# Rotation of the start-up transpose and projection stage over three PSUM banks

A Trainium2 kernel in raw Bass, reviewed for correctness before it was run.

## The reference

~~~python
import numpy as np
import jax
import jax.numpy as jnp
def _softmax(x, axis=-1):
    return jax.nn.softmax(x, axis=axis)
def _gelu(x):
    return jax.nn.gelu(x, approximate=True)
def _silu(x):
    return jax.nn.silu(x)
def _sigmoid(x):
    return jax.nn.sigmoid(x)
def _layernorm(x, axis=-1, eps=1e-5):
    m = jnp.mean(x, axis=axis, keepdims=True)
    v = jnp.var(x, axis=axis, keepdims=True)
    return (x - m) / jnp.sqrt(v + eps)
def _scatter_add(tgt, idx, src, axis=0):
    return tgt.at[idx].add(src)
def _segment_sum(src, seg, n):
    return jax.ops.segment_sum(src, seg, n)
kernel_name = 'mk_adj_preln_d1_adj_256_011546'
def setup_inputs(seed: int = 0):
    np.random.seed(seed)
    _w = jnp.asarray
    def _rec_inputs():
        import jax
        import jax.numpy as jnp
        _gk = jax.random.key(seed)
        x = -0.0005207 + 1.001 * jax.random.normal(jax.random.fold_in(_gk, 1), (8, 2048, 256), jnp.float32)
        _a = jax.random.bernoulli(jax.random.fold_in(_gk, 2), 0.00195312, (8, 2048, 2048))
        adj = _a.astype(jnp.int32)
        return x, adj
    x, adj = _rec_inputs()
    def _L0_gnn_setup():
        import jax, jax.numpy as jnp
        import numpy as np
        ALPHA = 0.2
        MASK_FILL = -9000000000000000.0
        key = jax.random.key(seed)
        k1, k2, k3, k4 = jax.random.split(key, 4)
        bs, N, fin, fout = (4, 2048, 256, 256)
        h = jax.random.normal(k1, (bs, N, fin), dtype=jnp.float32)
        attn_mask = jax.random.randint(k2, (bs, N, N), 0, 2, dtype=jnp.int32)
        W = jax.random.normal(k3, (fin, fout), dtype=jnp.float32) * 0.0884
        a = jax.random.normal(k4, (2 * fout, 1), dtype=jnp.float32) * 0.105
        return {'h': h, 'attn_mask': attn_mask, 'W': W, 'a': a}
    _L0_gnn_all = _L0_gnn_setup()
    _L0_gnn_in = {k: v for k, v in _L0_gnn_all.items() if k in ('W', 'a', )}
    del _L0_gnn_all
    return {
        "x": x,
        "adj": adj,
        "L0_gnn_W": _L0_gnn_in["W"],
        "L0_gnn_a": _L0_gnn_in["a"],
    }
def reference(x, adj, L0_gnn_W, L0_gnn_a):
    import jax
    import jax.numpy as jnp
    def _L0_gnn_ref(h, attn_mask, W, a):
        import jax, jax.numpy as jnp
        import numpy as np
        ALPHA = 0.2
        MASK_FILL = -9000000000000000.0
        fout = W.shape[1]
        Wh = jnp.einsum('bnf,fo->bno', h, W)
        a1 = a[:fout, 0]
        a2 = a[fout:, 0]
        f1 = Wh @ a1
        f2 = Wh @ a2
        e = f1[:, :, None] + f2[:, None, :]
        e = jnp.where(e >= 0, e, ALPHA * e)
        attention = jnp.where(attn_mask > 0, e, MASK_FILL)
        attention = jax.nn.softmax(attention, axis=1)
        h_prime = jnp.einsum('bij,bjo->bio', attention, Wh)
        return jax.nn.elu(h_prime)
    h = jnp.maximum(_layernorm(x, axis=-1), 0.0)
    x = x + _L0_gnn_ref(h, adj, L0_gnn_W, L0_gnn_a)
    return x
_drawn_inputs = setup_inputs
def setup_inputs(seed=0):
    import zlib
    import numpy as np
    out = dict(_drawn_inputs(seed))
    spreads = {}
    factors = {}
    for name, (base, spread) in spreads.items():
        noise = np.random.default_rng([zlib.crc32(name.encode()), seed]).standard_normal(out[name].shape)
        drawn = base * np.exp(spread * noise) if base else spread * noise
        out[name] = jnp.asarray(drawn.astype(out[name].dtype))
    for name, factor in factors.items():
        out[name] = (out[name] * factor).astype(out[name].dtype)
    return out
~~~

## The kernel before

This version passed the check below.

~~~python
from contextlib import ExitStack
from math import log
import concourse.bass as bass
from concourse import mybir
ALU = mybir.AluOpType
ACT = mybir.ActivationFunctionType
AX_X = mybir.AxisListType.X
F32 = mybir.dt.float32
F16 = mybir.dt.float16
BF16 = mybir.dt.bfloat16
I32 = mybir.dt.int32
ABSMAX = bass.bass_isa.ReduceOp.absmax
P = 128
ALPHA = 0.2
EPS = 1e-5
NOT_AN_EDGE = 2.0 ** 56
P_BITS = 14
W_TOP = 16.0
def graph_attention(nc, x, adj, W, a, out):
    B, N, F = x.shape
    FO = W.shape[1]
    C = N // P
    HALF = N // 2
    NB = HALF // P
    G = C // 2
    KC = F // P
    FW = FO + 2
    Q = N // 4
    R = 4
    RX = 4
    RY = 8
    assert F == FO == 256 and C == 16 and NB == 8 and G == 8
    with ExitStack() as ctx:
        def sb(name, shape, dt):
            return ctx.enter_context(nc.sbuf_tensor(name, shape, dt))
        def psum(name, shape, dt):
            return ctx.enter_context(nc.psum_tensor(name, shape, dt))
        def sem(name):
            return ctx.enter_context(nc.semaphore(name))
        raw = sb("raw", [P, 2, C, P], I32)
        neg = sb("neg", [P, 2, C, P], BF16)
        f1_row = sb("f1_row", [P, N], F32)
        f1_row_leaky = sb("f1_row_leaky", [P, N], F32)
        prob = sb("prob", [P, 2, N], F32)
        excess = sb("excess", [P, 2, Q], F32)
        direct = sb("direct", [P, 2, 2, HALF], F16)
        stored = sb("stored", [P, 2, G, 2, HALF], F16)
        wh = sb("wh", [P, C, FO], F32)
        v = sb("v", [P, C, 2, FO], F16)
        part = sb("part", [P, NB, FO], F32)
        z_direct = sb("z_direct", [P, NB, FO], F32)
        z_st = sb("z_st", [P, R, FO], F32)
        elu = sb("elu", [P, R, FO], F32)
        x_in = sb("x_in", [P, RX, F], F32)
        y = sb("y", [P, RY, FO], F32)
        xn = sb("xn", [P, 2, F], F32)
        h_t = sb("h_t", [P, 2, 2, KC, P], F16)
        f12 = sb("f12", [P, C, 2], F32)
        ident = sb("ident", [P, P], F32)
        ident_b = sb("ident_b", [P, P], BF16)
        w_flat, w_abs, a_flat, a_abs = (prob[:, 0, i * 512:(i + 1) * 512] for i in range(4))
        w_nat = w_flat.rearrange("p (k o) -> p k o", k=KC)
        a_row = a_flat.rearrange("p (s o) -> p s o", s=2)
        w_cat = prob[:, 1, 0:KC * FW].rearrange("p (k o) -> p k o", k=KC)
        w_hi = sb("w_hi", [P, KC, FW], F16)
        w_lo = sb("w_lo", [P, KC, FW], F16)
        tops = sb("tops", [P, 8], F32)
        stats = sb("stats", [P, 2, 6], F32)
        mv = sb("mv", [P, 2, 2], F32)
        var_eps = sb("var_eps", [P, 2], F32)
        rstd = sb("rstd", [P, 2], F32)
        offset = sb("offset", [P, 2], F32)
        minus_half = sb("minus_half", [P, 1], F32)
        top = sb("top", [P, 2, 2], F32)
        shift = sb("shift", [P, 2], F32)
        total = sb("total", [P, 2], F32)
        inv_total = sb("inv_total", [P, 2], F32)
        acc = psum("acc", [P, NB, FO], F32)
        acc_st = psum("acc_st", [P, 512], F32)
        tp = psum("tp", [P, 2, 512], F32)
        pre = psum("pre", [P, 512], F32)
        tp_b = [tp[:, h, :].bitcast(BF16) for h in range(2)]
        raw_in = [sem(f"raw_in{i}") for i in range(2)]
        x_in_s = [sem(f"x_in_s{i}") for i in range(RX)]
        x_res_in = [sem(f"x_res_in{i}") for i in range(RY)]
        y_out = [sem(f"y_out{i}") for i in range(RY)]
        w_in = sem("w_in")
        memset_done = sem("memset_done")
        ident_f = sem("ident_f")
        ident_ready = sem("ident_ready")
        const_ready = sem("const_ready")
        set_v = sem("set_v")
        w_max = sem("w_max")
        w_max_all = sem("w_max_all")
        w_ready = sem("w_ready")
        neg_ready = sem("neg_ready")
        tp_ready = sem("tp_ready")
        half_ready = sem("half_ready")
        row_scores = sem("row_scores")
        excess_ready = sem("excess_ready")
        last_scores = sem("last_scores")
        shift_ready = sem("shift_ready")
        prob_ready = sem("prob_ready")
        hi_direct = sem("hi_direct")
        hi_stored = sem("hi_stored")
        lo_direct = sem("lo_direct")
        lo_stored = sem("lo_stored")
        inv_ready = sem("inv_ready")
        v_hi = sem("v_hi")
        v_ready = sem("v_ready")
        direct_done = sem("direct_done")
        stored_done = sem("stored_done")
        part_ready = sem("part_ready")
        z_stored = sem("z_stored")
        z_direct_ready = sem("z_direct_ready")
        z_relu = sem("z_relu")
        z_exp = sem("z_exp")
        elu_ready = sem("elu_ready")
        y_ready = sem("y_ready")
        stats_s = sem("stats_s")
        mv_s = sem("mv_s")
        var_s = sem("var_s")
        rstd_s = sem("rstd_s")
        offset_s = sem("offset_s")
        xn_ready = sem("xn_ready")
        xt_ready = sem("xt_ready")
        ht_hi = sem("ht_hi")
        ht_ready = sem("ht_ready")
        wh_ps = sem("wh_ps")
        f_ready = sem("f_ready")
        wh_ready = sem("wh_ready")
        f1_piece = sem("f1_piece")
        f1_row_ready = sem("f1_row_ready")
        f1_leaky = sem("f1_leaky")
        passed_dve = sem("passed_dve")
        passed_sp = sem("passed_sp")
        k_out = tops[:, 5:6]
        k_f = tops[:, 6:7]
        LAST = B * C - 1
        def walk(eng, step):
            for j in range(-1, C):
                step(-1, j, -C + j)
            for j in range(C - 1):
                step(0, j, j)
            with eng.Fori(1, B - 1) as b:
                for j in range(-1, C - 1):
                    step(b, j, C + j)
            for j in range(-1, C):
                step(B - 1, j, LAST + 1 - C + j)
            for j in range(C):
                step(B, j, LAST + 1 + j)
        def chunk(s):
            return 0 <= s <= LAST
        def work_bank(c, s):
            return acc_st if s < 0 and c % 2 == 0 else pre
        def last_scores_to(b, j):
            return (C - 1) * (b if j >= 0 else b - 1) + j % C
        def stored_bank(q, s):
            return pre if s > LAST + 1 and q % 2 == 0 else acc_st
        def wait(eng, sem, count):
            if not isinstance(count, int) or count > 0:
                eng.wait_ge(sem, count)
        BEGUN = {**{q + 1: [q] for q in range(7)}, 8: [7, 8], 9: [9, 10], 10: [11], 11: [12, 13], 12: [14, 15]}
        def begun(j, s):
            return BEGUN.get(j, []) if s >= C else []
        def output_rows(b, i):
            r = (NB + i if i < NB else i - NB) * P
            return b - 1, slice(r, r + P)
        def h_prime(i):
            return z_st[:, i % R, :] if i < NB else z_direct[:, i - NB, :]
        block = ctx.enter_context(nc.Block())
        @block.sync
        def _(sp):
            sp.dma_start(w_nat, W.rearrange("(k p) o -> p k o", p=P)).then_inc(w_in, 16)
            sp.dma_start(a_flat,
                         a.rearrange("o one -> one o").to_broadcast([P, 2 * FO])).then_inc(w_in, 16)
            def step(b, j, s):
                t = C * b + j
                if chunk(s + 17):
                    wait(sp, xn_ready, t + 18 - RX)
                    c = j + 17
                    sp.dma_start(x_in[:, c % RX, :], x[b + c // C, c % C * P:(c % C + 1) * P, :]
                                 ).then_inc(x_in_s[c % RX], 16)
                if chunk(s + 2):
                    wait(sp, neg_ready, t + 1)
                    c = j + 2
                    sp.dma_start(raw[:, c % 2], adj[b + c // C].rearrange("(c p) j -> p c j", p=P)[
                        :, :, c % C * P:(c % C + 1) * P]).then_inc(raw_in[c % 2], 16)
                for i in begun(j, s):
                    sp.wait_ge(y_out[i % RY], 16 * (C // RY * (b - 1) + i // RY + 1))
                    sp.sem_inc(passed_sp, 1)
                    bo, rows = output_rows(b, i)
                    sp.dma_start(y[:, i % RY, :], x[bo, rows, :]).then_inc(x_res_in[i % RY], 16)
                for i in begun(j - 2, s):
                    sp.wait_ge(y_ready, C * (b - 1) + i + 1)
                    bo, rows = output_rows(b, i)
                    sp.dma_start(out[bo, rows, :], y[:, i % RY, :]).then_inc(y_out[i % RY], 16)
            for i in range(RY):
                sp.sem_inc(y_out[i], 16)
            walk(sp, step)
            for i in range(RY):
                sp.wait_ge(y_out[i], 16 * (C // RY * B + 1))
        @block.tensor
        def _(pe):
            def step(b, j, s):
                t = C * b + j
                def make_wh():
                    pe.wait_ge(ht_ready, t + 16)
                    if s == -15:
                        pe.wait_ge(w_ready, 1)
                    h = h_t[:, (j + 15) % 2]
                    terms = [(h_hilo, w, k) for h_hilo, w in ((0, w_hi), (0, w_lo), (1, w_hi)) for k in range(KC)]
                    for m, (part_h, w, k) in enumerate(terms):
                        last = nc.tensor.matmul(work_bank(j + 15, s)[:, 0:FW], h[:, part_h, k, :], w[:, k, :],
                                                start=(m == 0), stop=(m == len(terms) - 1))
                    last.then_inc(wh_ps, 1)
                def store_block():
                    ju = (j - 1) % C
                    q = ju % G
                    group = (ju // G + 1) % 2
                    pe.wait_ge(lo_stored, t - 1 - q)
                    if s > LAST + 2:
                        if ju >= 2:
                            pe.wait_ge(z_stored, G * (b - 1) + ju - 1)
                        else:
                            pe.wait_ge(part_ready, G * b)
                    elif s - 1 > G and s <= LAST + 1:
                        if 1 <= ju <= G:
                            pe.wait_ge(z_stored, G * (b + (j - 1) // C - 1) + ju)
                        elif ju == 0:
                            pe.wait_ge(part_ready, G * (b + (j - 1) // C))
                        else:
                            pe.wait_ge(part_ready, G * (b + (j - 1) // C) + ju - G)
                    bank = stored_bank(q, s)
                    for c in range(G):
                        p_st = stored[:, group, c]
                        v_c = v[:, group * G + c]
                        rows = slice(q * P, (q + 1) * P)
                        nc.tensor.matmul(bank[:, 0:FO], p_st[:, 0, rows], v_c[:, 0, :], start=(c == 0), stop=False)
                        nc.tensor.matmul(bank[:, 0:FO], p_st[:, 0, rows], v_c[:, 1, :], start=False, stop=False)
                        last = nc.tensor.matmul(bank[:, 0:FO], p_st[:, 1, rows], v_c[:, 0, :], start=False,
                                                stop=(c == G - 1))
                    last.then_inc(stored_done, 1)
                def spread_f1(piece):
                    for m in range(4):
                        last = nc.tensor.matmul(tp[:, piece % 2, m * P:(m + 1) * P],
                                                f12[:, 4 * piece + m, 0:1].to_broadcast([P, P]), ident[:],
                                                start=True, stop=True)
                    last.then_inc(f1_piece, 1)
                def transpose_h():
                    pe.wait_ge(xn_ready, t + 17)
                    wait(pe, wh_ready, t + 16 if s >= 0 else t + 15)
                    if s == -16:
                        pe.wait_ge(ident_f, 1)
                    for k in range(KC):
                        last = nc.tensor.transpose(work_bank(j + 16, s)[:, k * P:(k + 1) * P],
                                                   xn[:, j % 2, k * P:(k + 1) * P], ident[:])
                    last.then_inc(xt_ready, 1)
                if chunk(s + 16) and s < 0:
                    transpose_h()
                if j == 0 and chunk(s):
                    pe.wait_ge(f_ready, t + 12)
                    wait(pe, half_ready, 2 * t)
                    if s == 0:
                        pe.wait_ge(ident_f, 1)
                    spread_f1(0)
                    spread_f1(1)
                if chunk(s + 15) and j == 0:
                    make_wh()
                if j == 0 and chunk(s):
                    pe.wait_ge(f1_row_ready, 4 * b + 1)
                    spread_f1(2)
                if j == 0 and chunk(s):
                    pe.wait_ge(f_ready, t + 16)
                    pe.wait_ge(f1_row_ready, 4 * b + 2)
                    spread_f1(3)
                if chunk(s):
                    pe.wait_ge(neg_ready, t + 1)
                    if s == 0:
                        pe.wait_ge(ident_ready, 1)
                    for h in range(2):
                        wait(pe, half_ready, 2 * (t - 1) + h + 1)
                        if j == 0:
                            pe.wait_ge(f1_row_ready, 4 * b + 3 + h)
                        for m in range(NB):
                            last = nc.tensor.transpose(tp_b[h][:, m * P:(m + 1) * P], neg[:, j % 2, h * NB + m, :],
                                                       ident_b[:])
                        last.then_inc(tp_ready, 1)
                if G <= s - 1 <= LAST + G:
                    store_block()
                if chunk(s + 15) and j != 0:
                    make_wh()
                if chunk(s - 1):
                    ju = (j - 1) % C
                    pe.wait_ge(lo_direct, t)
                    pe.wait_ge(v_ready, t)
                    if ju == 0:
                        wait(pe, z_direct_ready, b + (j - 1) // C)
                    p_d = direct[:, ju % 2]
                    for m in range(NB):
                        rows = slice(m * P, (m + 1) * P)
                        nc.tensor.matmul(acc[:, m, :], p_d[:, 0, rows], v[:, ju, 0, :],
                                         start=(ju == 0 and m % 2 == 0), stop=False, skip_group_check=True)
                        nc.tensor.matmul(acc[:, m, :], p_d[:, 0, rows], v[:, ju, 1, :],
                                         start=False, stop=False, skip_group_check=True)
                        last = nc.tensor.matmul(acc[:, m, :], p_d[:, 1, rows], v[:, ju, 0, :],
                                                start=False, stop=(ju == C - 1), skip_group_check=True)
                    last.then_inc(direct_done, 1)
                if chunk(s + 16) and s >= 0:
                    transpose_h()
            walk(pe, step)
        @block.scalar
        def _(act):
            def step(b, j, s):
                t = C * b + j
                def take_f():
                    act.wait_ge(wh_ps, t + 16)
                    if s == -15:
                        act.wait_ge(w_ready, 1)
                    nc.scalar.activation(f12[:, (j + 15) % C, :], work_bank(j + 15, s)[:, FO:FW], ACT.Copy, scale=k_f
                                         ).then_inc(f_ready, 1)
                def split_h_high():
                    act.wait_ge(xt_ready, t + 17)
                    wait(act, wh_ps, t + 15)
                    nc.scalar.activation(h_t[:, j % 2, 0].rearrange("p k c -> p (k c)"), work_bank(j + 16, s)[:, 0:F],
                                         ACT.Relu).then_inc(ht_hi, 1)
                def keep_part():
                    if chunk(s - 1) and s - 1 >= G and (j - 1) % C >= G:
                        act.wait_ge(stored_done, t - G)
                        nc.scalar.activation(part[:, (j - 1) % G, :], acc_st[:, 0:FO], ACT.Copy, scale=k_out
                                             ).then_inc(part_ready, 1)
                def copy_f1(piece):
                    act.wait_ge(f1_piece, 4 * b + piece + 1)
                    nc.scalar.copy(f1_row[:, piece * 512:(piece + 1) * 512], tp[:, piece % 2, :]
                                   ).then_inc(f1_row_ready, 1)
                if j == 0 and chunk(s):
                    copy_f1(0)
                    copy_f1(1)
                    take_f()
                    copy_f1(2)
                    copy_f1(3)
                if chunk(s - 1):
                    ju = (j - 1) % C
                    act.wait_ge(inv_ready, t)
                    act.wait_ge(wh_ready, t)
                    if ju % G == 0:
                        wait(act, stored_done, t - 1 - G)
                    nc.scalar.activation(v[:, ju, 0, :], wh[:, ju, :], ACT.Copy, scale=inv_total[:, ju % 2:ju % 2 + 1]
                                         ).then_inc(v_hi, 1)
                for i in begun(j - 1, s):
                    if i >= R:
                        act.wait_ge(y_ready, C * (b - 1) + i - R + 1)
                    if i < NB:
                        act.wait_ge(z_stored, G * (b - 1) + i + 1)
                    nc.scalar.activation(elu[:, i % R, :], h_prime(i), ACT.Relu, scale=-1.0).then_inc(z_relu, 1)
                for i in begun(j - 1, s):
                    act.wait_ge(z_relu, C * (b - 1) + i + 1)
                    nc.scalar.activation(elu[:, i % R, :], elu[:, i % R, :], ACT.Exp, scale=-1.0).then_inc(z_exp, 1)
                if chunk(s + 16) and s < 0:
                    split_h_high()
                if chunk(s + 16) and s >= 0:
                    c = j % 2
                    act.wait_ge(offset_s, t + 17)
                    wait(act, xt_ready, t + 15)
                    nc.scalar.activation(xn[:, c, :], x_in[:, j % RX, :], ACT.Identity, scale=rstd[:, c:c + 1],
                                         bias=offset[:, c:c + 1]).then_inc(xn_ready, 1)
                if j == 1 and s >= C:
                    act.wait_ge(direct_done, C * b)
                    nc.scalar.activation(z_direct[:].rearrange("p m o -> p (m o)"),
                                         acc[:].rearrange("p m o -> p (m o)"),
                                         ACT.Copy, scale=k_out).then_inc(z_direct_ready, 1)
                if j == 0:
                    keep_part()
                if chunk(s + 1) and 0 <= j < C - 1:
                    if j == 0:
                        act.wait_ge(f1_row_ready, 4 * (b + 1))
                    act.wait_ge(f_ready, t + 2)
                    wait(act, last_scores, last_scores_to(b, j + 1) - 2)
                    nc.scalar.activation(excess[:, (j + 1) % 2, :], f1_row[:, N - Q:N], ACT.Relu, scale=ALPHA - 1.0,
                                         bias=f12[:, j + 1, 1:2]).then_inc(excess_ready, 1)
                if chunk(s):
                    act.wait_ge(half_ready, 2 * t + 2)
                    act.wait_ge(shift_ready, t + 1)
                    wait(act, inv_ready, t - 1)
                    nc.scalar.activation(prob[:, j % 2, :], prob[:, j % 2, :], ACT.Exp, scale=-1.0,
                                         bias=shift[:, j % 2:j % 2 + 1],
                                         accum_out=total[:, j % 2:j % 2 + 1]).then_inc(prob_ready, 1)
                if chunk(s + 15) and j != 0:
                    take_f()
                if chunk(s + 15):
                    act.wait_ge(wh_ps, t + 16)
                    wait(act, v_ready, t)
                    nc.scalar.activation(wh[:, (j + 15) % C, :], work_bank(j + 15, s)[:, 0:FO], ACT.Copy,
                                         scale=2.0 ** P_BITS).then_inc(wh_ready, 1)
                if j != 0:
                    keep_part()
                if chunk(s):
                    act.wait_ge(prob_ready, t + 1)
                    wait(act, direct_done, t - 1)
                    nc.scalar.copy(direct[:, j % 2, 0, :], prob[:, j % 2, 0:HALF]).then_inc(hi_direct, 1)
                if chunk(s + 16) and s >= 0:
                    split_h_high()
                if chunk(s):
                    if j % G == 0:
                        wait(act, stored_done, t - G)
                    nc.scalar.copy(stored[:, j % C // G, j % G, 0, :], prob[:, j % 2, HALF:N]).then_inc(hi_stored, 1)
            walk(act, step)
        @block.vector
        def _(dve):
            links = [0]
            def link(ins):
                links[0] += 1
                ins.then_inc(set_v, 1)
                dve.wait_ge(set_v, links[0])
            dve.wait_ge(w_in, 32)
            nc.vector.scalar_tensor_tensor(out=w_abs, in0=w_flat, scalar=-1.0, in1=w_flat, op0=ALU.mult,
                                           op1=ALU.max)
            link(nc.vector.scalar_tensor_tensor(out=a_abs, in0=a_flat, scalar=-1.0, in1=a_flat, op0=ALU.mult,
                                                op1=ALU.max))
            nc.vector.reduce_max(tops[:, 0:1], w_abs, AX_X).then_inc(w_max, 1)
            link(nc.vector.reduce_max(tops[:, 1:2], a_abs, AX_X))
            dve.wait_ge(w_max_all, 1)
            link(nc.vector.tensor_scalar(tops[:, 2:3], tops[:, 1:2], 1e-30, None, ALU.max))
            link(nc.vector.tensor_scalar(tops[:, 3:4], tops[:, 7:8], 1e-30, None, ALU.max))
            link(nc.vector.reciprocal(tops[:, 0:2], tops[:, 2:4]))
            link(nc.vector.tensor_scalar(tops[:, 4:5], tops[:, 1:2], W_TOP, None, ALU.mult))
            link(nc.vector.tensor_scalar(tops[:, 5:6], tops[:, 3:4], 2.0 ** -P_BITS / W_TOP, None, ALU.mult))
            link(nc.vector.tensor_scalar(tops[:, 6:7], tops[:, 3:4], tops[:, 2:3], None, ALU.mult))
            link(nc.vector.tensor_scalar(tops[:, 6:7], tops[:, 6:7], -1.0 / W_TOP, None, ALU.mult))
            link(nc.vector.tensor_scalar(a_flat, a_flat, tops[:, 0:1], None, ALU.mult))
            link(nc.vector.tensor_scalar(w_cat[:, :, 0:FO], w_nat, tops[:, 4:5], None, ALU.mult))
            for k in range(KC):
                for side in range(2):
                    link(nc.vector.tensor_tensor(w_abs[:, 0:FO], w_cat[:, k, 0:FO], a_row[:, side, :], ALU.mult))
                    link(nc.vector.reduce_sum(w_cat[:, k, FO + side:FO + side + 1], w_abs[:, 0:FO], AX_X))
            link(nc.vector.tensor_scalar(w_cat[:, :, FO + 1:FW], w_cat[:, :, FO + 1:FW], ALPHA - 1.0, None, ALU.mult))
            link(nc.vector.tensor_copy(w_hi[:], w_cat))
            nc.vector.tensor_tensor(w_lo[:], w_cat, w_hi[:], ALU.subtract).then_inc(w_ready, 1)
            def step(b, j, s):
                t = C * b + j
                def split_h():
                    dve.wait_ge(ht_hi, t + 16)
                    nc.vector.scalar_tensor_tensor(out=h_t[:, (j + 15) % 2, 1].rearrange("p k c -> p (k c)"),
                                                   in0=work_bank(j + 15, s)[:, 0:F],
                                                   scalar=0.0, in1=h_t[:, (j + 15) % 2, 0].rearrange("p k c -> p (k c)"),
                                                   op0=ALU.max, op1=ALU.subtract).then_inc(ht_ready, 1)
                def statistics():
                    c = (j + 17) % 2
                    dve.wait_ge(x_in_s[(j + 17) % RX], 16 * (C // RX * b + (j + 17) // RX + 1))
                    wait(dve, offset_s, t + 16)
                    nc.vector.bn_stats(stats[:, c, :], x_in[:, (j + 17) % RX, :]).then_inc(stats_s, 1)
                def aggregate():
                    c = (j + 17) % 2
                    dve.wait_ge(stats_s, t + 18)
                    dve.sem_inc(passed_dve, 1)
                    nc.vector.bn_aggr(mv[:, c, :], stats[:, c, :]).then_inc(mv_s, 1)
                def add_eps():
                    c = (j + 17) % 2
                    dve.wait_ge(mv_s, t + 18)
                    nc.vector.tensor_scalar(var_eps[:, c:c + 1], mv[:, c, 1:2], EPS, None, ALU.add).then_inc(var_s, 1)
                def make_offset():
                    c = j % 2
                    dve.wait_ge(rstd_s, t + 17)
                    wait(dve, xn_ready, t + 15)
                    nc.vector.tensor_scalar(offset[:, c:c + 1], mv[:, c, 0:1], rstd[:, c:c + 1], -1.0, ALU.mult,
                                            ALU.mult).then_inc(offset_s, 1)
                def normalise():
                    c = j % 2
                    dve.wait_ge(offset_s, t + 17)
                    wait(dve, xt_ready, t + 15)
                    nc.vector.tensor_scalar(xn[:, c, :], x_in[:, j % RX, :], rstd[:, c:c + 1], offset[:, c:c + 1],
                                            ALU.mult, ALU.add).then_inc(xn_ready, 1)
                def make_mask():
                    j1 = j + 1
                    dve.wait_ge(raw_in[j1 % 2], 16 * (C // 2 * b + j1 // 2 + 1))
                    wait(dve, tp_ready, 2 * t)
                    nc.vector.tensor_scalar(neg[:, j1 % 2], raw[:, j1 % 2], 0.0, NOT_AN_EDGE, ALU.is_le, ALU.mult
                                            ).then_inc(neg_ready, 1)
                def split_v():
                    ju = (j - 1) % C
                    dve.wait_ge(v_hi, t)
                    nc.vector.scalar_tensor_tensor(out=v[:, ju, 1, :], in0=wh[:, ju, :],
                                                   scalar=inv_total[:, ju % 2:ju % 2 + 1],
                                                   in1=v[:, ju, 0, :], op0=ALU.mult, op1=ALU.subtract
                                                   ).then_inc(v_ready, 1)
                def invert_sums():
                    ju = (j - 1) % 2
                    dve.wait_ge(prob_ready, t)
                    wait(dve, v_ready, t - 2)
                    nc.vector.reciprocal(inv_total[:, ju:ju + 1], total[:, ju:ju + 1]).then_inc(inv_ready, 1)
                if s < 0:
                    statistics()
                    if chunk(s + 16):
                        make_offset()
                    aggregate()
                    if chunk(s + 16):
                        normalise()
                    add_eps()
                    if chunk(s + 15):
                        split_h()
                if j == 0 and s >= 0:
                    if chunk(s + 16):
                        make_offset()
                    if chunk(s - 1):
                        invert_sums()
                    if chunk(s + 17):
                        statistics()
                    if chunk(s + 15):
                        split_h()
                    if chunk(s + 1):
                        make_mask()
                    if chunk(s + 17):
                        aggregate()
                    if chunk(s + 17):
                        add_eps()
                if chunk(s) and j == 0:
                    for piece, cols in ((1, slice(0, 1024)), (2, slice(1024, 1536)), (3, slice(1536, N))):
                        dve.wait_ge(f1_row_ready, 4 * b + piece + 1)
                        nc.vector.tensor_scalar(f1_row_leaky[:, cols], f1_row[:, cols], ALPHA, None, ALU.mult
                                                ).then_inc(f1_leaky, 1)
                if chunk(s):
                    if j == 0:
                        dve.wait_ge(f1_leaky, 3 * (b + 1))
                    wait(dve, lo_stored, t - 1)
                    rows = slice(0, N if j == 0 else N - Q)
                    nc.vector.scalar_tensor_tensor(out=prob[:, j % 2, rows], in0=f1_row[:, rows],
                                                   scalar=f12[:, j % C, 1:2], in1=f1_row_leaky[:, rows],
                                                   op0=ALU.subtract, op1=ALU.min).then_inc(row_scores, 1)
                if chunk(s - 1) and j == 0:
                    split_v()
                if chunk(s - 1) and j != 0:
                    invert_sums()
                if chunk(s + 16) and j != 0 and s >= 0:
                    make_offset()
                if chunk(s + 15) and j not in (0, 1) and s >= 0:
                    split_h()
                if chunk(s):
                    dve.wait_ge(row_scores, t + 1)
                    for h in range(2):
                        half = slice(h * HALF, (h + 1) * HALF)
                        dve.wait_ge(tp_ready, 2 * t + h + 1)
                        if h == 1 and j != 0:
                            dve.wait_ge(last_scores, last_scores_to(b, j))
                        dve.sem_inc(passed_dve, 1)
                        nc.vector.tensor_tensor_reduce(
                            out=prob[:, j % 2, half], in0=tp_b[h], in1=prob[:, j % 2, half], scale=1.0, scalar=3.0e38,
                            op0=ALU.add, op1=ALU.min, accum_out=top[:, j % 2, h:h + 1]).then_inc(half_ready, 1)
                        if h == 0 and chunk(s + 15) and j == 1:
                            split_h()
                if chunk(s - 1) and j != 0:
                    split_v()
                if chunk(s):
                    dve.wait_ge(half_ready, 2 * t + 2)
                    nc.vector.tensor_scalar(shift[:, j % 2:j % 2 + 1], top[:, j % 2, 0:1], top[:, j % 2, 1:2],
                                            P_BITS * log(2.0), ALU.min, ALU.add).then_inc(shift_ready, 1)
                if chunk(s + 17) and j != 0 and s >= 0:
                    statistics()
                for i in begun(j - 1, s):
                    dve.wait_ge(z_exp, C * (b - 1) + i + 1)
                    nc.vector.scalar_tensor_tensor(out=elu[:, i % R, :], in0=elu[:, i % R, :], scalar=-1.0,
                                                   in1=h_prime(i), op0=ALU.add, op1=ALU.max).then_inc(elu_ready, 1)
                if chunk(s + 17) and j != 0 and s >= 0:
                    aggregate()
                for i in begun(j, s):
                    if i < NB:
                        dve.wait_ge(stored_done, t - G)
                        dve.wait_ge(part_ready, G * (b - 1) + i + 1)
                        nc.vector.scalar_tensor_tensor(out=z_st[:, i % R, :],
                                                       in0=stored_bank(i, s)[:, 0:FO], scalar=k_out,
                                                       in1=part[:, i, :], op0=ALU.mult, op1=ALU.add
                                                       ).then_inc(z_stored, 1)
                if chunk(s + 17) and j != 0 and s >= 0:
                    add_eps()
                if chunk(s + 1) and j != 0:
                    make_mask()
            walk(dve, step)
        @block.gpsimd
        def _(pool):
            nc.gpsimd.memset(ident[:], 0.0).then_inc(memset_done, 1)
            nc.gpsimd.memset(minus_half[:], -0.5).then_inc(const_ready, 1)
            pool.wait_ge(memset_done, 1)
            nc.gpsimd.affine_select(out=ident[:], in_=ident[:], compare_op=ALU.not_equal, fill=1.0, base=0,
                                    pattern=[[-1, P]], channel_multiplier=1).then_inc(ident_f, 1)
            pool.wait_ge(ident_f, 1)
            nc.gpsimd.tensor_copy(ident_b[:], ident[:]).then_inc(ident_ready, 1)
            pool.wait_ge(w_max, 1)
            nc.gpsimd.partition_all_reduce(tops[:, 7:8], tops[:, 0:1], P, ABSMAX).then_inc(w_max_all, 1)
            pool.wait_ge(const_ready, 1)
            def step(b, j, s):
                t = C * b + j
                c = j + 17
                if chunk(s + 1) and 0 <= j < C - 1:
                    if j == 0:
                        pool.wait_ge(f1_leaky, 3 * (b + 1))
                    wait(pool, lo_stored, t)
                    pool.wait_ge(excess_ready, last_scores_to(b, j + 1))
                    nc.gpsimd.tensor_tensor(prob[:, (j + 1) % 2, N - Q:N], f1_row_leaky[:, N - Q:N],
                                            excess[:, (j + 1) % 2, :], ALU.subtract).then_inc(last_scores, 1)
                if chunk(s + 17):
                    pool.wait_ge(var_s, t + 18)
                    wait(pool, xn_ready, t + 16)
                    nc.gpsimd.tensor_tensor(rstd[:, c % 2:c % 2 + 1], var_eps[:, c % 2:c % 2 + 1], minus_half[:],
                                            ALU.pow).then_inc(rstd_s, 1)
                if chunk(s):
                    pool.wait_ge(hi_direct, t + 1)
                    wait(pool, direct_done, t - 1)
                    nc.gpsimd.tensor_tensor(direct[:, j % 2, 1, :], prob[:, j % 2, 0:HALF], direct[:, j % 2, 0, :],
                                            ALU.subtract).then_inc(lo_direct, 1)
                    st = stored[:, j % C // G, j % G]
                    pool.wait_ge(hi_stored, t + 1)
                    nc.gpsimd.tensor_tensor(st[:, 1, :], prob[:, j % 2, HALF:N], st[:, 0, :], ALU.subtract
                                            ).then_inc(lo_stored, 1)
                for i in begun(j - 1, s):
                    pool.wait_ge(elu_ready, C * (b - 1) + i + 1)
                    pool.wait_ge(x_res_in[i % RY], 16 * (C // RY * (b - 1) + i // RY + 1))
                    nc.gpsimd.tensor_tensor(y[:, i % RY, :], y[:, i % RY, :], elu[:, i % R, :], ALU.add
                                            ).then_inc(y_ready, 1)
            walk(pool, step)
def kernel(x, adj, L0_gnn_W, L0_gnn_a):
    import numpy as np
    import concourse.bacc as bacc
    from concourse.bass_utils import run_bass_kernel_spmd
    nc = bacc.Bacc("TRN2", target_bir_lowering=False, num_devices=1)
    arrays, args = {}, []
    for name, value in (("x", x), ("adj", adj), ("W", L0_gnn_W), ("a", L0_gnn_a)):
        value = np.ascontiguousarray(value)
        arrays[f"in_{name}"] = value
        args.append(nc.dram_tensor(f"in_{name}", value.shape, mybir.dt.from_np(value.dtype), kind="ExternalInput").ap())
    y = nc.dram_tensor("out", args[0].shape, F32, kind="ExternalOutput").ap()
    graph_attention(nc, *args, y)
    result = run_bass_kernel_spmd(nc, [arrays], core_ids=[0])
    return result.results[0]["out"]
~~~

## The change

Each of the first sixteen row chunks is transposed, split into high and low fp16 halves, and multiplied by W inside one PSUM work bank. The change rotates these chunks over `pre`, `acc_st` and the second half of `tp`, which is idle until the f1 rows are spread. With three banks the tensor engine may transpose a chunk one step earlier, so its wait on `wh_ready` is relaxed by one. A new wait at step 0 keeps `spread_f1` from overwriting the borrowed bank too early.

~~~diff
--- before.py
+++ after.py
@@ -151,9 +151,9 @@
                 step(B, j, LAST + 1 + j)
         def chunk(s):
             return 0 <= s <= LAST
         def work_bank(c, s):
-            return acc_st if s < 0 and c % 2 == 0 else pre
+            return (pre, acc_st, tp[:, 1, :])[c % 3] if s < 0 else pre
         def last_scores_to(b, j):
             return (C - 1) * (b if j >= 0 else b - 1) + j % C
         def stored_bank(q, s):
             return pre if s > LAST + 1 and q % 2 == 0 else acc_st
@@ -248,9 +248,9 @@
                                                 start=True, stop=True)
                     last.then_inc(f1_piece, 1)
                 def transpose_h():
                     pe.wait_ge(xn_ready, t + 17)
-                    wait(pe, wh_ready, t + 16 if s >= 0 else t + 15)
+                    wait(pe, wh_ready, t + 16 if s >= 0 else t + 14)
                     if s == -16:
                         pe.wait_ge(ident_f, 1)
                     for k in range(KC):
                         last = nc.tensor.transpose(work_bank(j + 16, s)[:, k * P:(k + 1) * P],
@@ -262,8 +262,9 @@
                     pe.wait_ge(f_ready, t + 12)
                     wait(pe, half_ready, 2 * t)
                     if s == 0:
                         pe.wait_ge(ident_f, 1)
+                        pe.wait_ge(wh_ready, C - 1)
                     spread_f1(0)
                     spread_f1(1)
                 if chunk(s + 15) and j == 0:
                     make_wh()
@@ -441,9 +442,10 @@
                 def split_h():
                     dve.wait_ge(ht_hi, t + 16)
                     nc.vector.scalar_tensor_tensor(out=h_t[:, (j + 15) % 2, 1].rearrange("p k c -> p (k c)"),
                                                    in0=work_bank(j + 15, s)[:, 0:F],
-                                                   scalar=0.0, in1=h_t[:, (j + 15) % 2, 0].rearrange("p k c -> p (k c)"),
+                                                   scalar=0.0,
+                                                   in1=h_t[:, (j + 15) % 2, 0].rearrange("p k c -> p (k c)"),
                                                    op0=ALU.max, op1=ALU.subtract).then_inc(ht_ready, 1)
                 def statistics():
                     c = (j + 17) % 2
                     dve.wait_ge(x_in_s[(j + 17) % RX], 16 * (C // RX * b + (j + 17) // RX + 1))
~~~

## The check

The check is the build for the chip, then a run in the instruction-level simulator with its race detector on. The run must end, and the outputs must be finite and agree with the reference within bounds. The ways it can end:

A. it passes
B. a data race: two accesses to the same memory (SBUF, PSUM or DRAM) that nothing orders, a PSUM bank conflict among them
C. a semaphore race: a wait that different increments can meet, or an increment or clear that is not ordered with a wait and can change what the wait sees
D. deadlock or hang: instructions wait on each other for ever, whether the build finds the cycle, the simulator stops, or the run times out
E. NaN or inf turns up in an output or on the way
F. wrong values: finite, but they differ from the reference by more than the check allows
G. a read of memory that was never written or still holds another tile's data, or an access out of bounds
H. the build refuses the kernel: no space, an operand or instruction that the hardware rules do not allow, or a check of the builder such as low-precision accumulation
I. the chip stops the program with an error

## The review, before the run

**Bank map.** In the start-up steps b = -1, so t = s = j - 16. Chunk i is transposed at j = i with `work_bank(j + 16, s)`, which gives bank (i+16)%3. One step later `split_h`, `make_wh`, `take_f` and the `wh` copy name it with `work_bank(j + 15, s)`, which is the same index. Chunk 0 gets `acc_st`, chunk 1 `tp[:, 1, :]`, chunk 2 `pre`, and so on up to chunk 13 in `tp[:, 1, :]`, chunk 14 in `pre` and chunk 15 in `acc_st`.

**Reuse distance, safe.** `transpose_h` now waits for `wh_ready` >= t+14 = i-2, so chunks 0 to i-3 have been copied out. Chunk i-3 is the previous owner of the bank. Its `take_f` precedes its `wh` copy on ACT, and its `split_h` precedes its `make_wh` through `ht_ready`.

**Borrowed `tp` half, safe.** Its last owner is chunk 13, which needs `wh_ready` >= 14. `pe.wait_ge(wh_ready, C - 1)` asks for 15 before `spread_f1(1)`. The same wait also clears chunk 14's copy out of `pre` before `make_wh` for chunk 15 overwrites that bank.

**`h_t` and `xn`, safe.** Their waits on `wh_ps` t+15 and `xt_ready` t+15 are unchanged and still cover two slots.

**Deadlock, none found.** The fifteenth `wh_ready` comes from ACT at s = -1. It needs only `make_wh` of chunk 14, which precedes the new wait in PE order.

**Shapes, safe.** `tp[:, 1, :]` is a [P, 512] fp32 view of exactly one bank. Slicing it again is legal, as `tp_b[h][:, ...]` already does.

**Least trusted place: chunk 15 crossing from s = -1 to s = 0.**
- The transpose at j = 15 uses `work_bank(31, -1)`. 31 % 3 = 1, so it writes `acc_st`, and `split_h_high` reads `acc_st`.
- The DVE's `split_h` for this chunk runs at j = 0, s = 0 and reads `work_bank(15, 0)`. Because s is not negative, that is `pre`.
- The old rule had 31 % 2 = 1, so it chose `pre` on both sides of the crossing. Modulo 3 breaks that match.

**What `pre` holds then.** It is chunk 14's bank. PE at s = -1 issues the transpose of chunk 15 and then `make_wh` for chunk 14, which writes `pre[:, 0:258]` after `ht_ready` >= 15.

**What orders the DVE read.** `split_h` waits only for `ht_hi` >= 16.
- That count comes from ACT's `split_h_high` of chunk 15, which waits for `xt_ready` >= 16 and `wh_ps` >= 14.
- `make_wh` of chunk 14 is the fifteenth `wh_ps`, and it comes after the sixteenth `xt_ready` in PE order. Neither wait covers it.
- The DVE's earlier waits at s = 0 (`rstd_s`, `xn_ready`, `x_in_s`, `offset_s`) do not lead back to `wh_ps` 15 either.
- In the other direction, `make_wh` of chunk 14 waits for `split_h` of chunk 14, not of chunk 15.

So a PE write and a DVE read of `pre[:, 0:256]` are unordered. ACT's `take_f` and `wh` copy of chunk 14 also read that bank, unordered with the DVE. The Trainium skill's page "PSUM — Partial Sum Buffer" says two engines on one bank and quadrant at once collide, even when both only read.

**Values.** Whatever the timing, the low half becomes relu(`pre`) minus chunk 15's high half. Hi plus lo is then another chunk's data, so Wh for rows 1920–2047 of batch 0 is wrong. The magnitudes are finite in fp16. The comparison would fail too, but only after the run, while the race is visible at step 0.

**Chances.** A 2%, B 74%, C 1%, D 2%, E 2%, F 16%, G 1%, H 1%, I 1%.

Forecast: B

## The result

The version failed with a data race.

~~~text
PsumBankConflict: PSUM bank conflict (core 0): DVE READ(pre) and the earlier PE WRITE(pre) both use PSUM bank 7, partitions 0-31, and nothing orders them: the earlier instruction is PE instruction #122 and engine DVE is only synchronized with PE instructions through #116. Two engines may not access one 2048-byte PSUM bank within the same 32-partition quadrant at the same time, reads included and whether or not their bytes overlap (here partitions 0-127 on PE and 0-127 on DVE): the bank is one single-ported RAM per partition and the hardware does not arbitrate. On trn2 the NEFF runs to completion and NRT reports TRAINIUM_NC_ERROR_TYPE_PSUM_COLLISION (NRT_EXEC_COMPLETED_WITH_ERR, code 1004), a colliding read can return corrupted data and a colliding Activation or DVE write is mostly dropped; measured for every pairing of a PE write, an Activation read or write and a DVE read or write in one block, clean across quadrants and across banks. Order the two with a semaphore wait, or put them on different banks. (neuron-cc's scheduler fences such pairs, in a pass concourse does not run; Tile serializes the accesses to each PSUM bank.)
Prior Instruction I-972 :  PE Matmult out=[dt.float32@pre_set:[[512, 128], [1, 258]]] in=[dt.float16@w_hi_set+258:[[516, 128], [1, 258]], dt.float16@h_t_set+384:[[1024, 128], [1, 128]]] start_tensor_calc=False stop_tensor_calc=True tile_size=(128, 128) tile_position=(0, 0)  update:S[wh_ps]++1
Current Instruction I-6994 : DVE TensorScalarPtr wait:S[ht_hi]>=16 out=[dt.float16@h_t_set+768:[[1024, 128], [1, 256]]] in=[dt.float32@pre_set:[[512, 128], [1, 256]], 0, dt.float16@h_t_set+512:[[1024, 128], [1, 256]]] op0=AluOpType.max reverse0=False op1=AluOpType.subtract reverse1=False apply_transpose=False is_tensor_scalar_addr=False is_scalar_tensor_tensor=True is_tensor_tensor_scan=False negate_second_output=False  update:S[ht_ready]++1
~~~

## The repair

A later version passed the same check. Against the failing version:

~~~diff
--- before.py
+++ after.py
@@ -152,7 +152,7 @@
         def chunk(s):
             return 0 <= s <= LAST
         def work_bank(c, s):
-            return (pre, acc_st, tp[:, 1, :])[c % 3] if s < 0 else pre
+            return (pre, acc_st, tp[:, 1, :])[(c - C) % 3] if s < 0 else pre
         def last_scores_to(b, j):
             return (C - 1) * (b if j >= 0 else b - 1) + j % C
         def stored_bank(q, s):
~~~

## Why

The fault is in `return (pre, acc_st, tp[:, 1, :])[c % 3] if s < 0 else pre`. The bank depends on the chunk index only while `s < 0`, and from `s = 0` on it is always `pre`. Chunk 15 is the one start-up chunk that straddles the boundary. It is transposed at j = 15, s = -1, but `split_h` and `make_wh` handle it at j = 0, s = 0.

**The two names.** `transpose_h` and `split_h_high` call `work_bank(31, -1)`. Since 31 % 3 = 1, they use `acc_st`. One step later `split_h` calls `work_bank(15, 0)` and gets `pre`. The earlier rule used `c % 2 == 0` for `acc_st`, and 31 is odd, so both sides were `pre`.

**Who else is in `pre`.** Chunk 14 is named by c = 30, and 30 % 3 = 0, so it owns `pre`. Its `make_wh` runs at s = -1, after the transpose of chunk 15 in PE order.

**The message, counted.** A start-up chunk costs PE two transposes and six matmuls.
- After s = -16 there are 2 instructions, and each later step adds 8, so s = -2 ends at 114.
- The two transposes of chunk 15 are #115 and #116.
- The six matmuls of chunk 14 are #117 to #122.

This matches "PE instruction #122" and "only synchronized with PE instructions through #116". The operands agree. `h_t_set+384` is slot 0, low part, k = 1, which is the last term for an even chunk. The DVE writes `h_t_set+768`, the low part of slot 1, and waits `S[ht_hi]>=16`, which is t = 0 and so chunk 15.

**Why nothing orders them.** The sixteenth `ht_hi` comes from ACT's `split_h_high` at s = -1. That waits for `xt_ready` >= 16, which is #116, and `wh_ps` >= 14, which is #114. ACT reaches its wait for `wh_ps` >= 15 only later in that step, in `take_f`. So the DVE may read `pre` while chunk 14's projection is still being written there.

**The repair.** It changes only the index, to `(c - C) % 3`, so chunk i uses bank i % 3.
- Chunk 15 gets 15 % 3 = 0, which is `pre`, on both sides of s = 0.
- Chunk 14 moves to `tp[:, 1, :]`, so #117 to #122 no longer touch `pre`. The last PE write there before the DVE read is #116, which the DVE already knows of.
- The previous owner of `pre` is chunk 12, and the transpose of chunk 15 waits for `wh_ready` >= 13.
- The last owner of the borrowed `tp` half is now chunk 14, and `pe.wait_ge(wh_ready, C - 1)` asks for exactly 15.

This is a cure and does not merely silence the check, because the reader now opens the bank in which its data lies. A semaphore between #122 and the DVE would have ordered this pair and left the DVE reading the wrong data.

The relaxed wait `t + 14`, the added wait at s = 0 and the reflowed `in1=` line play no part in the fault.

The run stopped at the conflict. That the output would also have been wrong follows from the code but was not run.

## On a chip

Yes: the page "PSUM — Partial Sum Buffer" and the tool message both say that two engines in one bank and quadrant at once raise PSUM_COLLISION and can corrupt the read. Even if the two never met in time, the code makes the DVE subtract chunk 15's high half from another chunk's data, so Wh for the last 128 rows of batch 0 would be wrong (not run).

## The review in hindsight

The review was right, and for the reason the run shows. The deciding step was to evaluate `work_bank` on both sides of s = 0: `work_bank(31, -1)` gives `acc_st` and `work_bank(15, 0)` gives `pre`. It then asked what `pre` held, and followed `ht_hi` >= 16 back to `xt_ready` >= 16 and `wh_ps` >= 14 to show that chunk 14's `make_wh` was not covered. The message names the same pair of instructions.

It also saw that the wrong bank means wrong values, and chose B over F because the conflict is reached at step 0, before any comparison of outputs. Its further claim, that ACT's reads of chunk 14 are also unordered with the DVE, is not in the message and stays untested. The "Bank map" paragraph says the later stages use "the same index". That holds within the start-up steps; at s = 0 chunk 15's index is 15 instead of 31 and its bank differs too, as the review itself shows further down.

## What to carry to other kernels

When a rotation of buffers covers only a start-up phase and then falls back to one fixed buffer, evaluate the selector for the item that is written in the last start-up step and read in the first steady one. Changing the modulus can change which buffer that item gets, so check that the rotation ends on the fixed buffer. Checking the reuse distance inside the phase does not cover this crossing. A bank conflict between a reader and an unrelated producer can mean that the reader names the wrong bank, so check the address before adding a semaphore.
